# Per-slot variants of the indirect row gather in the windowed edge passes (plain, bf16 view, bounds-checked, byte view)

A Trainium2 kernel in raw Bass, reviewed for correctness before it was run.

## The reference

~~~python
import numpy as np
import jax
import jax.numpy as jnp
def _softmax(x, axis=-1):
    return jax.nn.softmax(x, axis=axis)
def _gelu(x):
    return jax.nn.gelu(x, approximate=True)
def _silu(x):
    return jax.nn.silu(x)
def _sigmoid(x):
    return jax.nn.sigmoid(x)
def _layernorm(x, axis=-1, eps=1e-05):
    m = jnp.mean(x, axis=axis, keepdims=True)
    v = jnp.var(x, axis=axis, keepdims=True)
    return (x - m) / jnp.sqrt(v + eps)
def _scatter_add(tgt, idx, src, axis=0):
    return tgt.at[idx].add(src)
def _segment_sum(src, seg, n):
    return jax.ops.segment_sum(src, seg, n)
kernel_name = 'mk_gnn_resnorm_d2_gnn_r8_042810'
def setup_inputs(seed: int=0):
    np.random.seed(seed)
    _w = jnp.asarray
    def _rec_inputs():
        import jax
        import jax.numpy as jnp
        _gk = jax.random.key(seed)
        x = -0.0001006 + 1 * jax.random.normal(jax.random.fold_in(_gk, 1), (12500, 96), jnp.float32)
        _s = jax.random.randint(jax.random.fold_in(_gk, 2), (200000,), 0, 12500, jnp.int32)
        _d = jax.random.randint(jax.random.fold_in(_gk, 3), (200000,), 0, 12500, jnp.int32)
        _loop = jnp.arange(12500, dtype=jnp.int32)
        src = jnp.concatenate([_s, _d, _loop])
        dst = jnp.concatenate([_d, _s, _loop])
        _o = jnp.argsort(dst, stable=True)
        src = src[_o]
        dst = dst[_o]
        edge_attr_4 = 0.000714719 + 1.00021 * jax.random.normal(jax.random.fold_in(_gk, 11), (412500, 4), jnp.float32)
        edge_weight1 = 0.000614103 + 0.999867 * jax.random.normal(jax.random.fold_in(_gk, 13), (412500, 1), jnp.float32)
        return (x, src, dst, edge_attr_4, edge_weight1)
    x, src, dst, edge_attr_4, edge_weight1 = _rec_inputs()
    def _L0_gnn_setup():
        import jax, jax.numpy as jnp
        import numpy as np
        N = 6250
        E = 100000
        C = 96
        def _lin_params(key, fan_in, fan_out):
            k1, k2 = jax.random.split(key)
            bound = 1.0 / np.sqrt(fan_in)
            W = jax.random.uniform(k1, (fan_in, fan_out), minval=-bound, maxval=bound, dtype=jnp.float32)
            b = jax.random.uniform(k2, (fan_out,), minval=-bound, maxval=bound, dtype=jnp.float32)
            return (W, b)
        def _gine_conv(x, src, dst, e, W1, b1, W2, b2):
            msg = jax.nn.relu(x[src] + e)
            agg = jax.ops.segment_sum(msg, dst, num_segments=x.shape[0])
            h = x + agg
            h = jax.nn.relu(h @ W1 + b1)
            h = jax.nn.relu(h @ W2 + b2)
            return h
        key = jax.random.key(seed)
        ks = jax.random.split(key, 10)
        x = jax.random.normal(ks[0], (N, C), dtype=jnp.float32)
        edge_index = jax.random.randint(ks[1], (2, E), 0, N, dtype=jnp.int64)
        edge_attr = jax.random.normal(ks[2], (E, 1), dtype=jnp.float32)
        W_l0, b_l0 = _lin_params(ks[3], 1, C)
        W_l1, b_l1 = _lin_params(ks[4], C, C)
        W00, b00 = _lin_params(ks[5], C, C)
        W01, b01 = _lin_params(ks[6], C, C)
        W10, b10 = _lin_params(ks[7], C, C)
        W11, b11 = _lin_params(ks[8], C, C)
        return {'x': x, 'edge_index': edge_index, 'edge_attr': edge_attr, 'W_l0': W_l0, 'b_l0': b_l0, 'W_l1': W_l1, 'b_l1': b_l1, 'W00': W00, 'b00': b00, 'W01': W01, 'b01': b01, 'W10': W10, 'b10': b10, 'W11': W11, 'b11': b11}
    _L0_gnn_all = _L0_gnn_setup()
    _L0_gnn_in = {k: v for k, v in _L0_gnn_all.items() if k in ('W_l0', 'b_l0', 'W_l1', 'b_l1', 'W00', 'b00', 'W01', 'b01', 'W10', 'b10', 'W11', 'b11')}
    del _L0_gnn_all
    def _L1_gnn_setup():
        import jax, jax.numpy as jnp
        import numpy as np
        EPS = 1e-05
        def _mlp(h, W, b, gamma, beta):
            h = jax.nn.relu(h @ W + b)
            mu = jnp.mean(h, axis=0)
            var = jnp.mean(jnp.square(h - mu), axis=0)
            return gamma * (h - mu) * jax.lax.rsqrt(var + EPS) + beta
        key = jax.random.key(seed)
        ks = jax.random.split(key, 10)
        N, E, C_in, C_out, E_dim = (6250, 100000, 96, 96, 4)
        x = jax.random.normal(ks[0], (N, C_in), dtype=jnp.float32)
        edge_index = jax.random.randint(ks[1], (2, E), 0, N, dtype=jnp.int64)
        edge_attr = jax.random.normal(ks[2], (E, E_dim), dtype=jnp.float32)
        s = lambda fan_in: 1.0 / np.sqrt(fan_in)
        W_node = jax.random.uniform(ks[3], (C_in, C_out), jnp.float32, -s(C_in), s(C_in))
        b_node = jnp.zeros((C_out,), jnp.float32)
        g_node = jnp.ones((C_out,), jnp.float32)
        beta_node = jnp.zeros((C_out,), jnp.float32)
        W_edge = jax.random.uniform(ks[4], (E_dim, C_out), jnp.float32, -s(E_dim), s(E_dim))
        b_edge = jnp.zeros((C_out,), jnp.float32)
        g_edge = jnp.ones((C_out,), jnp.float32)
        beta_edge = jnp.zeros((C_out,), jnp.float32)
        M_in = 2 * C_in + C_out
        W_msg = jax.random.uniform(ks[5], (M_in, C_out), jnp.float32, -s(M_in), s(M_in))
        b_msg = jnp.zeros((C_out,), jnp.float32)
        g_msg = jnp.ones((C_out,), jnp.float32)
        beta_msg = jnp.zeros((C_out,), jnp.float32)
        return dict(x=x, edge_index=edge_index, edge_attr=edge_attr, W_node=W_node, b_node=b_node, g_node=g_node, beta_node=beta_node, W_edge=W_edge, b_edge=b_edge, g_edge=g_edge, beta_edge=beta_edge, W_msg=W_msg, b_msg=b_msg, g_msg=g_msg, beta_msg=beta_msg)
    _L1_gnn_all = _L1_gnn_setup()
    _L1_gnn_in = {k: v for k, v in _L1_gnn_all.items() if k in ('W_node', 'b_node', 'g_node', 'beta_node', 'W_edge', 'b_edge', 'g_edge', 'beta_edge', 'W_msg', 'b_msg', 'g_msg', 'beta_msg')}
    del _L1_gnn_all
    return {'x': x, 'src': src, 'dst': dst, 'edge_attr_4': edge_attr_4, 'edge_weight1': edge_weight1, 'L0_gnn_W_l0': _L0_gnn_in['W_l0'], 'L0_gnn_b_l0': _L0_gnn_in['b_l0'], 'L0_gnn_W_l1': _L0_gnn_in['W_l1'], 'L0_gnn_b_l1': _L0_gnn_in['b_l1'], 'L0_gnn_W00': _L0_gnn_in['W00'], 'L0_gnn_b00': _L0_gnn_in['b00'], 'L0_gnn_W01': _L0_gnn_in['W01'], 'L0_gnn_b01': _L0_gnn_in['b01'], 'L0_gnn_W10': _L0_gnn_in['W10'], 'L0_gnn_b10': _L0_gnn_in['b10'], 'L0_gnn_W11': _L0_gnn_in['W11'], 'L0_gnn_b11': _L0_gnn_in['b11'], 'L1_gnn_W_node': _L1_gnn_in['W_node'], 'L1_gnn_b_node': _L1_gnn_in['b_node'], 'L1_gnn_g_node': _L1_gnn_in['g_node'], 'L1_gnn_beta_node': _L1_gnn_in['beta_node'], 'L1_gnn_W_edge': _L1_gnn_in['W_edge'], 'L1_gnn_b_edge': _L1_gnn_in['b_edge'], 'L1_gnn_g_edge': _L1_gnn_in['g_edge'], 'L1_gnn_beta_edge': _L1_gnn_in['beta_edge'], 'L1_gnn_W_msg': _L1_gnn_in['W_msg'], 'L1_gnn_b_msg': _L1_gnn_in['b_msg'], 'L1_gnn_g_msg': _L1_gnn_in['g_msg'], 'L1_gnn_beta_msg': _L1_gnn_in['beta_msg']}
def reference(x, src, dst, edge_attr_4, edge_weight1, L0_gnn_W_l0, L0_gnn_b_l0, L0_gnn_W_l1, L0_gnn_b_l1, L0_gnn_W00, L0_gnn_b00, L0_gnn_W01, L0_gnn_b01, L0_gnn_W10, L0_gnn_b10, L0_gnn_W11, L0_gnn_b11, L1_gnn_W_node, L1_gnn_b_node, L1_gnn_g_node, L1_gnn_beta_node, L1_gnn_W_edge, L1_gnn_b_edge, L1_gnn_g_edge, L1_gnn_beta_edge, L1_gnn_W_msg, L1_gnn_b_msg, L1_gnn_g_msg, L1_gnn_beta_msg):
    import jax
    import jax.numpy as jnp
    def _L0_gnn_ref(x, edge_index, edge_attr, W_l0, b_l0, W_l1, b_l1, W00, b00, W01, b01, W10, b10, W11, b11):
        import jax, jax.numpy as jnp
        import numpy as np
        N = 6250
        E = 100000
        C = 96
        def _lin_params(key, fan_in, fan_out):
            k1, k2 = jax.random.split(key)
            bound = 1.0 / np.sqrt(fan_in)
            W = jax.random.uniform(k1, (fan_in, fan_out), minval=-bound, maxval=bound, dtype=jnp.float32)
            b = jax.random.uniform(k2, (fan_out,), minval=-bound, maxval=bound, dtype=jnp.float32)
            return (W, b)
        def _gine_conv(x, src, dst, e, W1, b1, W2, b2):
            msg = jax.nn.relu(x[src] + e)
            agg = jax.ops.segment_sum(msg, dst, num_segments=x.shape[0])
            h = x + agg
            h = jax.nn.relu(h @ W1 + b1)
            h = jax.nn.relu(h @ W2 + b2)
            return h
        src, dst = (edge_index[0], edge_index[1])
        e = jax.nn.relu(edge_attr @ W_l0 + b_l0) @ W_l1 + b_l1
        h = _gine_conv(x, src, dst, e, W00, b00, W01, b01)
        h = jax.nn.relu(h)
        h = _gine_conv(h, src, dst, e, W10, b10, W11, b11)
        h = jax.nn.relu(h)
        return h
    def _L1_gnn_ref(x, edge_index, edge_attr, W_node, b_node, g_node, beta_node, W_edge, b_edge, g_edge, beta_edge, W_msg, b_msg, g_msg, beta_msg):
        import jax, jax.numpy as jnp
        import numpy as np
        EPS = 1e-05
        def _mlp(h, W, b, gamma, beta):
            h = jax.nn.relu(h @ W + b)
            mu = jnp.mean(h, axis=0)
            var = jnp.mean(jnp.square(h - mu), axis=0)
            return gamma * (h - mu) * jax.lax.rsqrt(var + EPS) + beta
        node_feat = _mlp(x, W_node, b_node, g_node, beta_node)
        edge_feat = _mlp(edge_attr, W_edge, b_edge, g_edge, beta_edge)
        row, col = (edge_index[0], edge_index[1])
        message = jnp.concatenate([x[row], x[col], edge_feat], axis=1)
        message = _mlp(message, W_msg, b_msg, g_msg, beta_msg)
        agg = jax.ops.segment_sum(message, col, num_segments=node_feat.shape[0])
        return agg + node_feat
    edge_index = jnp.stack([src, dst])
    x = _layernorm(x + _L0_gnn_ref(x, edge_index, edge_weight1, L0_gnn_W_l0, L0_gnn_b_l0, L0_gnn_W_l1, L0_gnn_b_l1, L0_gnn_W00, L0_gnn_b00, L0_gnn_W01, L0_gnn_b01, L0_gnn_W10, L0_gnn_b10, L0_gnn_W11, L0_gnn_b11), axis=-1)
    x = _layernorm(x + _L1_gnn_ref(x, edge_index, edge_attr_4, L1_gnn_W_node, L1_gnn_b_node, L1_gnn_g_node, L1_gnn_beta_node, L1_gnn_W_edge, L1_gnn_b_edge, L1_gnn_g_edge, L1_gnn_beta_edge, L1_gnn_W_msg, L1_gnn_b_msg, L1_gnn_g_msg, L1_gnn_beta_msg), axis=-1)
    return x
_drawn_inputs = setup_inputs
def setup_inputs(seed=0):
    import zlib
    import numpy as np
    out = dict(_drawn_inputs(seed))
    spreads = {'L1_gnn_b_node': (0.0, 0.1),
     'L1_gnn_g_node': (1.0, 0.6),
     'L1_gnn_beta_node': (0.0, 0.633),
     'L1_gnn_b_edge': (0.0, 0.1),
     'L1_gnn_g_edge': (1.0, 0.2),
     'L1_gnn_beta_edge': (0.0, 0.1),
     'L1_gnn_b_msg': (0.0, 0.1),
     'L1_gnn_g_msg': (1.0, 0.2),
     'L1_gnn_beta_msg': (0.0, 0.1)}
    factors = {'L0_gnn_b00': 3.708, 'L0_gnn_b10': 8.0, 'L0_gnn_b11': 8.0}
    for name, (base, spread) in spreads.items():
        noise = np.random.default_rng([zlib.crc32(name.encode()), seed]).standard_normal(out[name].shape)
        drawn = base * np.exp(spread * noise) if base else spread * noise
        out[name] = jnp.asarray(drawn.astype(out[name].dtype))
    for name, factor in factors.items():
        out[name] = (out[name] * factor).astype(out[name].dtype)
    return out
~~~

## The kernel before

This version passed the check below.

Parts that the change does not touch are left out, as marked.

~~~python
from contextlib import ExitStack
import concourse.bass as bass
from concourse import mybir
F32 = mybir.dt.float32
BF16 = mybir.dt.bfloat16
I32 = mybir.dt.int32
ALU = mybir.AluOpType
ACT = mybir.ActivationFunctionType
AX_X = mybir.AxisListType.X
P = 128
T = 26
W = 112
R = 32
CH = 4
CHUNKS = [(t, min(CH, T - t)) for t in range(0, T, CH)]
NC_ = len(CHUNKS)
V = 4
U = 2
LEAD = 2
EARLY = 2
NB = 4
Q = V * NC_
QH = U * NC_
NODE_TILES = 2
UN = 10
EPS = 1e-5
def slabs_of(edges):
    return -(-edges // (T * P * V)) * V
def inner_steps(n, npad, slabs):
    halves, step = slabs // U, NODE_TILES * P
    steps = min((n * (halves - 1) // halves - P) // step, npad // step, halves - 1)
    return max(steps // (V // U) * (V // U), 0)
GROUPS = [(c, c) for c in range(NC_)]
def group_tiles(g):
    first, last = GROUPS[g]
    return CHUNKS[first][0], sum(CHUNKS[last])
def need(eng, sem, count):
    if not isinstance(count, int) or count > 0:
        eng.wait_ge(sem, count)
def opening(k):
    return isinstance(k, int) and k == 0
def repeat(eng, n, body):
    body(0)
    if n > 1:
        with eng.Fori(1, n) as k:
            body(k)
def phases(eng, iters, start, body):
    body(0, 0)
    for lo, hi, late in ((1, start, 0), (start, min(start + 1, iters), 1), (start + 1, iters, 2)):
        if lo < hi:
            with eng.Fori(lo, hi) as k:
                body(k, late)
class Marks:
    def __init__(self, sem, *names):
        self.sem, self.names = sem, names
    def of(self, ins):
        ins.then_inc(self.sem, 1)
    def wait(self, eng, name, i):
        eng.wait_ge(self.sem, len(self.names) * i + self.names.index(name) + 1)
def staged(eng, iters, width, plan, ahead=None, start=None, side=()):
    parts = V // U
    half = width // parts
# ... lines 63 to 69 left out
    def body(k, late):
        if ahead:
            ahead(k)
        for q in range(width):
            beside(k, late, q)
            for lag, stage in plan:
                if q >= lag:
                    stage(k, q - lag)
                elif not opening(k):
                    stage(k - 1, q - lag + width)
    phases(eng, iters, iters if start is None else start, body)
    for place, stage in side:
        if place >= half and start < iters:
# ... lines 83 to 90 left out
def gnn_kernel(nc, a, out):
    NPAD, C = a["x_rows"].shape
    N = a["nodes"]
    E = a["edges"]
    S = slabs_of(E)
    ITERS = S // V
    STEP = NODE_TILES * P
    STEPS = NPAD // STEP
    TILES = NPAD // P
    EPAD = S * T * P
    C1 = C + 1
    D = a["ea_nat"].shape[0]
    KW = a["w_hid0"].shape[0]
    KE = a["w_hid1"].shape[0]
    HEADS = S * NC_
    COLS = EPAD // P
    PAIRS = V // U
    FIRST = ITERS - inner_steps(N, NPAD, S) // PAIRS
    PIECE = COLS // ITERS
    assert STEPS % UN == 0 and COLS % ITERS == 0 and S <= P and N < NPAD and C + R <= P
    ctx = ExitStack()
    with ctx:
        def sb(name, shape, dt=F32, where=ctx):
            return where.enter_context(nc.sbuf_tensor(name, shape, dt))
        stage = [0]
        def pools(where, **banks):
            stage[0] += 1
            return {n: [where.enter_context(nc.psum_tensor(f"ps{stage[0]}_{n}{i}", [P, 512], F32)) for i in range(k)]
                    for n, k in banks.items()}
        class Sems(dict):
# ... lines 121 to 123 left out
            def __missing__(self, n):
                self[n] = nc.alloc_semaphore(f"{self.block}_{n}")
                return self[n]
            def clear(self):
                nc.clear_and_free_semaphores(list(self.values()))
                nc.all_engine_barrier()
        sums = sb("sums", [C + 2, NPAD])
        rel = sb("rel", [P, S * T])
        head_i = sb("head_i", [1, HEADS], I32)
# ... lines 133 to 145 left out
        w_e1 = sb("w_e1", [C, C])
        w_conv = [[sb(f"w_conv{l}_{i}", [C1, C]) for i in range(2)] for l in range(2)]
        b_conv = [[sb(f"b_conv{l}_{i}", [C, 1]) for i in range(2)] for l in range(2)]
        w_wide = sb("w_wide", [C1, 3 * C])
        w_msg_e = sb("w_msg_e", [C, C])
        b_msg = sb("b_msg", [1, C])
        c_all = sb("c_all", [P, C])
        acc = [sb(f"acc{i}", [P, NODE_TILES * C]) for i in range(2)]
        gb_edge = sb("gb_edge", [C, 2])
        gb_msg = sb("gb_msg", [C, 2])
        gb_node = sb("gb_node", [P, 2 * C])
        w_fin = sb("w_fin", [C + 2, C])
        node_g = sb("node_g", [P, C])
        node_b = sb("node_b", [P, C])
        is_node = sb("is_node", [P, TILES])
        sumsq = sb("sumsq", [P, C])
        slab_mv = sb("slab_mv", [C, S * 2])
        tmp = sb("tmp", [P, 16])
        lift = sb("lift", [C, C + 2])
        slab_sum = sb("slab_sum", [C, S])
        h1_rows = nc.dram_tensor("h1_rows", (NPAD, C), F32, kind="Internal").ap()
        p_rows = nc.dram_tensor("p_rows", (NPAD, C), F32, kind="Internal").ap()
        q_rows = nc.dram_tensor("q_rows", (NPAD, C), F32, kind="Internal").ap()
        w_parts = nc.dram_tensor("w_parts", (4, EPAD), BF16, kind="Internal").ap()
        ea_parts = nc.dram_tensor("ea_parts", (3 * D + 1, EPAD), BF16, kind="Internal").ap()
        nf_rows = nc.dram_tensor("nf_rows", (NPAD, C), F32, kind="Internal").ap()
        w_hid0_rows = nc.dram_tensor("w_hid0_rows", (KW, C), BF16, kind="Internal").ap()
        near = nc.dram_tensor("near", (S, T * P), BF16, kind="Internal").ap()
        early_idx = [sb(f"early_idx{j}", [P, T], I32) for j in range(V)]
        early_got = [sb(f"early_got{j}", [P, T * C]) for j in range(EARLY)]
        next_pass = {p: {f"idx{j}": nc.alloc_semaphore(f"{p}_idx{j}") for j in range(V)} for p in ("last", "conv1")}
        early = {n: nc.alloc_semaphore(f"early_{n}") for j in range(EARLY) for n in (f"got{j}{g}" for g in range(len(GROUPS)))}
        early |= {n: nc.alloc_semaphore(f"early_{n}") for n in ("const", "cols", "nearout", *(f"idx{j}" for j in range(V)))}
        consts = [(ident, a["ident"]), (node_row, a["node_row"]), (first, a["first"]), (is_node, a["is_node"]),
                  (w_e0, a["w_e0"]),
                  (w_msg_e, a["w_msg_e"]), (b_msg, a["b_msg"]), (gb_edge, a["gb_edge"]),
                  (gb_msg, a["gb_msg"]), (w_wide, a["w_wide"]),
                  (gb_node, a["gb_node"].to_broadcast([P, 2 * C]))]
        for l in range(2):
            for i in range(2):
                consts += [(w_conv[l][i], a[f"w_conv{l}_{i}"]), (b_conv[l][i], a[f"b_conv{l}_{i}"])]
        def load_slab_idx(sp, to, slab, sem):
            sp.dma_start(to[:], a["src_t"][bass.ds(slab, 1)].rearrange("s p t -> (s p) t")).then_inc(sem, 16)
        def gather(gp, table, to, index, t, sem):
            gp.indirect_dma_start(to[:, t * C:(t + 1) * C], None, table, bass.IndirectOffsetOnAxis(index[:, t:t + 1], 0)).then_inc(sem, 16)
        def chain(eng, sem):
            count = [0]
            def go(ins):
                count[0] += 1
                ins.then_inc(sem, 1)
                return count[0]
            def done():
                eng.wait_ge(sem, count[0])
            return go, done
        def split(go, done, v, x, parts):
            for i, part in enumerate(parts):
                go(v.tensor_copy(part, x))
                done()
                if i < 2:
                    go(v.tensor_tensor(x, x, part, ALU.subtract))
                    done()
        class Preparation:
            def __init__(self, where):
                self.dst_i = sb("dst_i", [P, S * T], I32, where)
                self.dst_n = sb("dst_n", [S, T * P], I32, where)
                self.near_f = sb("near_f", [S, T * P], F32, where)
                self.inside = sb("inside", [P, T * P], BF16, where)
                self.heads = sb("heads", [1, HEADS], I32, where)
                self.heads_s = sb("heads_s", [S, NC_], I32, where)
                self.head_s = sb("head_s", [S, NC_], F32, where)
                self.head_f = sb("head_f", [1, HEADS], F32, where)
                self.base_f = sb("base_f", [1, S], F32, where)
                self.due = sb("due", [1, S], F32, where)
                self.ahead = sb("ahead", [1, S], F32, where)
                self.near_b = sb("near_b", [S, T * P], BF16, where)
            def gathers(self, gp, s):
                for j in range(EARLY):
                    gp.wait_ge(early[f"idx{j}"], 16)
                    for g in range(len(GROUPS)):
                        for t in range(*group_tiles(g)):
                            gather(gp, a["x_rows"], early_got[j], early_idx[j], t, early[f"got{j}{g}"])
            def loads(self, sp, s):
                dst_i, dst_n, heads, heads_s, due = self.dst_i, self.dst_n, self.heads, self.heads_s, self.due
                for j in range(V):
                    load_slab_idx(sp, early_idx[j], j, early[f"idx{j}"])
                sp.dma_start(heads[:], a["heads"]).then_inc(s["set_heads"], 16)
                sp.dma_start(heads_s[:], a["heads_s"]).then_inc(s["set_heads"], 16)
                sp.dma_start(due[:], a["due"]).then_inc(s["set_heads"], 16)
                sp.dma_start(dst_i[:], a["dst_t"]).then_inc(s["set_dst"], 16)
                sp.dma_start(dst_n[:], a["dst_n"]).then_inc(s["set_near"], 16)
            def store_near(self, sp, s):
# ... lines 237 to 252 left out
            def windows(self, v, s, base_bank, count_bank):
# ... lines 254 to 287 left out
                for c, (t0, nt) in enumerate(CHUNKS):
                    go(v.tensor_scalar(near_f[:, t0 * P:(t0 + nt) * P], dst_n[:, t0 * P:(t0 + nt) * P],
                                       head_s[:, c:c + 1], None, ALU.subtract))
                done()
                v.tensor_copy(near_b[:], near_f[:]).then_inc(s["set_near"], 16)
# ... lines 293 to 297 left out
                done()
                go(v.tensor_scalar(tmp[0:1, 4:5], tmp[0:1, 4:5], tmp[0:1, 5:6], None, ALU.subtract))
                go(v.tensor_scalar(tmp[0:1, 6:7], tmp[0:1, 6:7], tmp[0:1, 7:8], None, ALU.subtract))
                done()
                go(v.tensor_scalar(tmp[0:1, 2:3], tmp[0:1, 4:5], tmp[0:1, 6:7], float(2 * E), ALU.add, ALU.is_equal))
# ... lines 303 to 309 left out
        def edge_pass(name, table, y=None, split_edges=False, stats=False, last=False):
            K = KE + 1 if last else KW
            HC = C + R if last else C
            M = C1 if last else C
            with ExitStack() as st:
                if split_edges:
# ... lines 316 to 326 left out
                    with ExitStack() as place:
                        prep = Preparation(place)
                idx = early_idx
                got = early_got + [sb(f"{name}_got{j}", [P, T * C], F32, st) for j in range(EARLY, V)]
                AT = 64 if stats else 0
                row = [sb(f"{name}_row{r}", [AT + K, T * P], BF16, st) for r in range(U)]
                hid = [sb(f"{name}_hid{i}", [P, CH * P], F32, st) for i in range(2)]
                msg = [sb(f"{name}_msg{i}", [P, CH * C], F32, st) for i in range(2)] if last else None
                part = [sb(f"{name}_part{i}", [P, 3 * CH * C1], BF16, st) for i in range(NB)]
                folded = sb(f"{name}_folded", [W, C1], F32, st)
# ... lines 337 to 349 left out
                WIDE, TW = 2 * NODE_TILES * C, 2 * NODE_TILES
# ... lines 351 to 366 left out
                if not last:
                    z = sb(f"{name}_z", [C1, STEP], F32, st)
                    END = STEPS - inner_steps(N, NPAD, S)
                    assert END % 2 == 0 and 2 * STEP <= 512
                    def end_part(at, n, parts=P):
                        return [got[V - 1 - w][0:parts, at:at + n] for w in range(END // 2)]
                    z_end, rows_end = end_part(0, 2 * STEP, C1), end_part(2 * STEP, 2 * WIDE)
                    if stats:
# ... lines 375 to 395 left out
                s.update(early if split_edges else next_pass[name])
                following = None if last else next_pass["conv1" if split_edges else "last"]
                block = st.enter_context(nc.Block())
                NEAR = 3
# ... lines 400 to 403 left out
                def load_rows(sp, r, slab):
# ... lines 405 to 408 left out
                    if last:
                        sp.dma_start(row[r][KE:KE + 1, :], near[bass.ds(slab, 1), :]).then_inc(s[f"row{r}"], 16)
                    if stats:
                        for i in range(3):
                            n = 3 * D + 1
                            sp.dma_start(srow[r][i * n:(i + 1) * n, :], ea_parts[:, at]).then_inc(s[f"srow{r}"], 16)
                ROWS = 16 * (4 if last else 3)
# ... lines 416 to 483 left out
                def batch_statistics(v, slab, q, b, n):
# ... lines 485 to 490 left out
                    if c == NC_ - 1:
# ... lines 492 to 495 left out
                        v.wait_ge(s["flush"], slab + 1)
                        v.tensor_copy(slab_mv[:, bass.ds(slab * 2, 2)], mv1[:]).then_inc(s["keep"], 1)
                def add_gathered(v, j, q, b, n):
                    t0, nt = CHUNKS[q % NC_]
                    v.wait_ge(s["pre"], n + 1)
                    at = ps["pre"][b][:, 0:nt * C]
                    v.tensor_tensor(at, at, got[j][:, t0 * C:(t0 + nt) * C], ALU.add).then_inc(s["add"], 1)
                def add_squares(v, q, b, n):
                    nt = CHUNKS[q % NC_][1]
# ... lines 505 to 507 left out
                def prepare(v):
# ... lines 509 to 533 left out
                    if split_edges:
# ... lines 535 to 542 left out
                        for x, m, to in ((hid_f[0], pick[0], w_hid0[:]), (hid_f[1], pick[1], w_hid1[0:KE, 0:C])):
                            K = x.shape[0]
# ... lines 545 to 605 left out
                START = max(1, ITERS - STEPS // PAIRS) if last else FIRST
# ... lines 607 to 614 left out
                def node_y(i):
                    return y[:, bass.ds(i * (NODE_TILES * C), NODE_TILES * C)]
                def store_rows(act, i, table, tile):
                    act.dma_start(table[node_cols(i), :].rearrange("(t p) c -> p t c", p=P),
                                  tile.rearrange("p (t c) -> p t c", c=C)).then_inc(s["n_out"], 16)
# ... lines 620 to 763 left out
                def end_y(w):
                    at = end_at(w) // P * C
                    return y[:, at:at + WIDE]
                def end_rows(table, w, tiles):
                    at = end_at(w)
                    return table[at:at + tiles * P, :].rearrange("(t p) c -> p t c", p=P)
                def rows_of(x, tiles):
                    return x[:, 0:tiles * C].rearrange("p (t c) -> p t c", c=C)
                ENDS = range(0 if last else END // 2)
# ... lines 773 to 849 left out
                def vector_end(v):
# ... lines 851 to 886 left out
                    add_end(v, sq_end, acc[1], s["e_sq"], 1, s["e_acc1"])
                def add_end(eng, x, to, ready, each, sem):
                    n = 0
                    for w in ENDS:
                        eng.wait_ge(ready, each * (w + 1))
                        for h in range(2):
                            need(eng, sem, n)
                            eng.tensor_tensor(to[:], to[:], x[w][:, h * NODE_TILES * C:(h + 1) * NODE_TILES * C],
                                              ALU.add).then_inc(sem, 1)
                            n += 1
                    eng.wait_ge(sem, n)
                def sync_end(sp):
                    if split_edges:
# ... lines 900 to 904 left out
                        return
                    sp.dma_start(p_rows[NPAD - 1:NPAD, :], none[:]).then_inc(s["pad"], 16)
                    for w in ENDS:
                        sp.wait_ge(s["e_rows"], 2 * (w + 1))
                        full = TW - (1 if w == len(ENDS) - 1 else 0)
                        sp.dma_start(end_rows(p_rows, w, full), rows_of(rows_end[w], full)).then_inc(s["e_out"], 16)
                        if full < TW:
                            sp.dma_start(p_rows[NPAD - P:NPAD - 1, :], rows_end[w][0:P - 1, full * C:TW * C]).then_inc(s["e_out"], 16)
                    for w in ENDS:
                        sp.wait_ge(s["e_rf"], TW * (w + 1))
# ... lines 915 to 918 left out
                def gpsimd_end(gp):
                    if stats:
                        gp.wait_ge(s["e_a"], len(ENDS))
                        gp.memset(sums[0:C, NPAD - END * STEP:NPAD], 0.0).then_inc(s["e_clear"], 1)
                        gp.wait_ge(s["e_clear"], 1)
                def end_steps(eng):
# ... lines 925 to 929 left out
                def node_steps(eng, lo, summed):
# ... lines 931 to 939 left out
                    if eng is nc.tensor and not last:
                        for sem, count in summed:
                            eng.wait_ge(sem, count)
                        eng.nop(nofuse=True)
                    if stages and lo < STEPS:
# ... lines 945 to 947 left out
                def sync_windows(sp):
                    def free(sem, k, j):
                        if not opening(k) or j >= U:
                            sp.wait_ge(s[sem], Q * k + NC_ * (j - U + 1))
                            sp.nop(nofuse=True)
                    def landed(k, j):
                        for g in range(len(GROUPS)):
                            t0, t1 = group_tiles(g)
                            sp.wait_ge(s[f"got{j}{g}"], 16 * (t1 - t0) * k)
                            sp.nop(nofuse=True)
                    def slab_idx(k, j):
# ... lines 959 to 961 left out
                    def next_idx(k, j, final):
# ... lines 963 to 967 left out
                        elif not last:
                            landed(k + 1, j + LEAD - V)
                            load_slab_idx(sp, idx[j + LEAD - V], j + LEAD - V, following[f"idx{j + LEAD - V}"])
                    def slab_rows(k, j):
                        r = j % U
# ... lines 973 to 976 left out
                        if last:
                            free("pre", k, j)
                            _, firsts = nc.values_load_multi_w_load_instructions(
                                head_i[0:1, bass.ds((k * V + j) * NC_, NC_)], engines=(mybir.EngineType.SP,), min_val=0, max_val=N - R,
                                skip_runtime_bounds_check_because="head_i is clamped where it is made")
                            for c, h in enumerate(firsts):
                                sp.dma_start(w_q[r][C:C + R, c * C:(c + 1) * C], q_rows[bass.ds(h, R), :]).then_inc(s[f"q{r}"], 16)
                    if not split_edges:
                        for j in range(V - LEAD, V):
                            load_idx(sp, j, j)
                    def body(k, late, final=False):
                        if split_edges:
                            load_piece(sp, k)
# ... lines 990 to 1005 left out
                def load_piece(sp, k):
# ... lines 1007 to 1009 left out
                    sp.dma_start(e_f[:].rearrange("p (d i) -> p d i", d=D),
                                 a["ea_nat"][:, :, bass.ds(k * PIECE, PIECE)].rearrange("d p i -> p d i")).then_inc(s["ef"], 16)
                def store_parts(sp, k):
                    sp.wait_ge(s["estep"], k + 1)
                    sp.nop(nofuse=True)
                    for i in range(3):
                        sp.dma_start(ea_parts[i * D:(i + 1) * D, :].rearrange("d (p i) -> p d i", p=P)[:, :, bass.ds(k * PIECE, PIECE)],
                                     e_p[:, i * D * PIECE:(i + 1) * D * PIECE].rearrange("p (d i) -> p d i", d=D)
                                     ).then_inc(s["eout"], 16)
                def copy_piece(act, k):
                    act.wait_ge(s["ef"], 16 * (k + 1))
                    need(act, s["estep"], k)
                    act.copy(ps["e"][0][:, 0:D * PIECE], e_f[:]).then_inc(s["ecopy"], 1)
                def split_piece(v, k):
                    v.wait_ge(s["ecopy"], k + 1)
                    need(v, s["eout"], 48 * k)
                    n = D * PIECE
                    rest = ps["e"][0][:, 0:n]
                    for i in range(3):
                        part = e_p[:, i * n:(i + 1) * n]
                        ins = v.tensor_copy(part, rest)
                        ins.then_inc(s["estep"] if i == 2 else s["ecut"], 1)
                        if i < 2:
                            v.wait_ge(s["ecut"], 4 * k + 2 * i + 1)
                            v.tensor_tensor(rest, rest, part, ALU.subtract).then_inc(s["ecut"], 1)
                            v.wait_ge(s["ecut"], 4 * k + 2 * i + 2)
                def gpsimd_windows(gp):
                    def close(k, q, i):
                        if i == 0:
                            sem, count = "seg", Q * k + q - 4 - (6 if opening(k) else 0)
                        elif i == 2:
                            sem, count = "pre", Q * k + q - 1 - (4 if opening(k) else 0)
                        else:
                            return
                        if not opening(k) or count > 0:
                            gp.wait_ge(s[sem], count)
                            gp.nop(nofuse=True)
                    def body(k, near=False):
                        for j in range(V):
                            for g, (_, end) in enumerate(GROUPS):
                                if not opening(k):
                                    gp.wait_ge(s["add"], Q * (k - 1) + NC_ * j + end + 1)
                                if g == 0:
                                    gp.wait_ge(s[f"idx{j}"], 16 * (k + 1))
                                gp.nop(nofuse=True)
                                if split_edges and opening(k) and j < EARLY:
                                    continue
                                for i, t in enumerate(range(*group_tiles(g))):
                                    if near:
                                        close(k, NC_ * j + g, i)
                                    gather(gp, table, got[j], idx[j], t, s[f"got{j}{g}"])
                    body(0, near=not split_edges)
                    if split_edges:
                        with gp.Fori(1, NEAR) as k:
                            body(k)
                    with gp.Fori(NEAR if split_edges else 1, ITERS) as k:
                        body(k, near=True)
                def tensor_windows(pe):
                    def hidden_rows(k, q):
                        j, c, _, _ = chunk(q)
                        r = j % U
                        if c == 0:
                            pe.wait_ge(s[f"row{r}"], ROWS * (turn(k, j) + 1))
                        hidden(pe, r, q, Q * k + q)
                        if stats:
                            if c == 0:
                                pe.wait_ge(s[f"srow{r}"], 48 * (turn(k, j) + 1))
                            features(pe, r, q, q % 2, Q * k + q, left(k, q))
                    def pre(k, q):
                        j, c, t0, nt = chunk(q)
                        pe.wait_ge(s["rhid"], Q * k + q + 1)
                        need(pe, s["part2"], left(k, q))
                        if last:
                            pe.wait_ge(s["hot_t"], Q * k + q + 1)
                            if c == 0:
                                pe.wait_ge(s[f"qc{j % U}"], turn(k, j) + 1)
                        for t in range(nt):
                            mm = pe.matmul(ps["pre"][q % 2][:, t * C:(t + 1) * C], hid[q % 2][0:P if last else C1, t * P:(t + 1) * P],
                                           w_q[j % U][:, c * C:(c + 1) * C] if last else w_e0[:], start=True, stop=True)
                        mm.then_inc(s["pre"], 1)
                    def segment(k, q):
                        j, c, t0, nt = chunk(q)
                        r = j % U
                        if c == 0:
                            need(pe, s[f"win{r}"], turn(k, j))
                        pe.wait_ge(s["part2"], Q * k + q + 1)
                        pe.wait_ge(s["hot"], Q * k + q + 1)
                        for t in range(nt):
                            mm = sum_tile(pe, ps["win"][r], hot[q % 2], q, t, t0 + t == 0, t0 + t == T - 1)
                        mm.then_inc(s["seg"], 1)
                    def turn_window(k, q):
                        j, c, _, _ = chunk(q)
                        if c == NC_ - 1:
                            pe.wait_ge(s["wsum"], k * V + j + 1)
                            pe.transpose(turned[j % U][0:M, :], folded[:, 0:M], ident[0:W, 0:W]).then_inc(s["turned"], 1)
                    def summed(i):
# ... lines 1106 to 1109 left out
                def scalar_windows(act):
# ... lines 1111 to 1117 left out
                    if last:
                        plan += [(1, lambda k, q: square_message(act, q, q % 2, Q * k + q, left(k, q)))]
                    staged(act, ITERS, Q, plan, ahead=(lambda k: copy_piece(act, k)) if split_edges else None,
                           start=START, side=node_stages(act))
                def vector_windows(v):
                    def near_rows(k, q):
# ... lines 1124 to 1126 left out
                        v.tensor_scalar(hid[q % 2][C:C + R, 0:nt * P], ps["hid"][0][C:C + R, 0:nt * P],
                                        0.0, None, ALU.is_equal).then_inc(s["hot_t"], 1)
                    def fold_window(k, q):
                        j, c, _, _ = chunk(q)
# ... lines 1131 to 1136 left out
                    def add_window(k, q):
                        j, c, _, _ = chunk(q)
                        if c < NC_ - 1:
                            return
                        b = v.value_load(base_i[0:1, bass.ds(k * V + j, 1)], min_val=0, max_val=N - W)
                        r = j % U
                        v.wait_ge(s["turned"], k * V + j + 1)
                        need(v, s[f"win{1 - r}"], turn(k, j) + r)
                        at = sums[0:M, bass.ds(b, W)]
                        if last:
                            v.tensor_reduce(slab_sum[:, bass.ds(k * V + j, 1)], turned[r][0:C, :], AX_X, ALU.add).then_inc(s["ssum"], 1)
                        v.tensor_tensor(at, at, turned[r][0:M, :], ALU.add).then_inc(s[f"win{r}"], 1)
                    def one_hot(k, q):
                        j, _, t0, nt = chunk(q)
                        need(v, s["seg"], left(k, q))
                        v.tensor_tensor(hot[q % 2][:, 0:nt * W].rearrange("p (t w) -> p t w", w=W),
                                        iota[:, 0:W].unsqueeze(1).to_broadcast([P, nt, W]),
                                        rel[:, bass.ds((k * V + j) * T + t0, nt)].unsqueeze(2).to_broadcast([P, nt, W]),
                                        ALU.is_equal).then_inc(s["hot"], 1)
                    def add_rows(k, q):
                        j, c, _, _ = chunk(q)
                        for g, (start, _) in enumerate(GROUPS):
                            if c == start:
                                t0, t1 = group_tiles(g)
                                v.wait_ge(s[f"got{j}{g}"], 16 * (t1 - t0) * (k + 1))
                        add_gathered(v, j, q, q % 2, Q * k + q)
                    def add_constants(k, q):
# ... lines 1164 to 1178 left out
                    if last:
                        plan += [(0, add_constants), (2, lambda k, q: add_squares(v, q, q % 2, Q * k + q))]
                    staged(v, ITERS, Q, plan, ahead=(lambda k: split_piece(v, k)) if split_edges else None,
                           start=START, side=node_stages(v))
                NW = TILES
                def sync_general(sp):
# ... lines 1185 to 1194 left out
                    def body(k):
                        if not opening(k):
                            sp.wait_ge(s["slab"], k)
                            sp.nop(nofuse=True)
                        load_slab_idx(sp, idx[0], k, s["gidx"])
                        load_rows(sp, 0, k)
                    if split_edges:
                        for j in range(V):
                            sp.wait_ge(s[f"idx{j}"], 16)
                        for j in range(EARLY):
                            for g in range(len(GROUPS)):
                                t0, t1 = group_tiles(g)
                                sp.wait_ge(s[f"got{j}{g}"], 16 * (t1 - t0))
                    sp.nop(nofuse=True)
                    repeat(sp, S, body)
                def gpsimd_general(gp):
                    def body(k):
# ... lines 1212 to 1216 left out
                        for t in range(T):
                            gather(gp, table, got[0], idx[0], t, s["ggot"])
                            if last:
                                gather(gp, q_rows, got[1], q_idx, t, s["qgot"])
                    repeat(gp, S, body)
                def tensor_general(pe):
# ... lines 1223 to 1260 left out
                def vector_general(v):
                    if split_edges:
                        repeat(v, ITERS, lambda k: split_piece(v, k))
                    def body(k):
                        need(v, s["slab"], k)
                        v.tensor_scalar(dst[:], rel[:, bass.ds(k * T, T)], base_all[:, bass.ds(k, 1)], None,
                                        ALU.add).then_inc(s["dst"], 1)
                        v.wait_ge(s["dst"], k + 1)
                        if last:
                            v.tensor_scalar(q_idx[:], dst[:], 0.0, None, ALU.max).then_inc(s["qidx"], 1)
                        for c, (t0, nt) in enumerate(CHUNKS):
                            n = k * NC_ + c
# ... lines 1273 to 1279 left out
                            if last:
                                if c == 0:
                                    v.wait_ge(s["qgot"], 16 * T * (k + 1))
                                at = got[0][:, t0 * C:(t0 + nt) * C]
                                v.tensor_tensor(at, at, got[1][:, t0 * C:(t0 + nt) * C], ALU.add).then_inc(s["qadd"], 1)
                                v.wait_ge(s["qadd"], 2 * n + 1)
                                at3 = at.rearrange("p (t c) -> p t c", c=C)
# ... lines 1287 to 1310 left out
                def both(eng, windows, general):
# ... lines 1312 to 1314 left out
                    def in_general():
# ... lines 1316 to 1320 left out
                        if stats and eng is nc.sync:
                            eng.dma_start(p_rows[NPAD - 1:NPAD, :], none[:]).then_inc(s["pad"], 16)
                            eng.wait_ge(s["pad"], 16)
                    flag = eng.value_load(fits[:], min_val=0, max_val=1)
# ... lines 1325 to 1335 left out
                def _(sp):
                    if split_edges:
                        prep.loads(sp, s)
                        sp.dma_start(w_f[:], a["w_nat"].rearrange("o p i -> (o p) i")).then_inc(s["wf"], 16)
                        for to, src in hid_loads:
                            sp.dma_start(to[:], src).then_inc(s["hf"], 16)
                        prep.store_near(sp, s)
                        for to, src in consts:
                            sp.dma_start(to[:], src).then_inc(s["const"], 16)
                        sp.wait_ge(s["nearout"], 16)
                        sp.wait_ge(s["set_fits"], 1)
# ... lines 1347 to 1361 left out
                def _(pe):
                    if split_edges:
                        prep.products(pe, s, base_bank, count_bank)
                    if last:
                        pe.wait_ge(s["f_in"], 2)
                        pe.matmul(ps["f"][0][:, 0:C], spread[:], w_msg_e[:], start=True, stop=False)
                        pe.matmul(ps["f"][0][:, 0:C], ones[0:1, :], b_msg[:], start=False, stop=True).then_inc(s["f_pe"], 1)
                        pe.wait_ge(s["t_in"], 1)
                        pe.matmul(ps["tot"][0][:, 0:2 * C], ones[:], tot[:], start=True, stop=True).then_inc(s["t_pe"], 1)
# ... lines 1371 to 1425 left out
        def finish(y):
            BANK, BANKS, TURN = 5, 4, 10
            ON_POOL, LAST_POOL, LAST_DVE = 5, 3, 3
            GS, PAIRS_OF = TILES // BANK, TURN // BANK
            HS = TILES // TURN
            assert TILES % TURN == 0 and BANK * C <= 512
            with ExitStack() as st:
# ... lines 1433 to 1461 left out
                def _(pe):
                    pe.matmul(ps["sq"][0][0:C, 0:1], sumsq[:], ones[:, 0:1], start=True, stop=True).then_inc(s["sq"], 1)
                    pe.wait_ge(s["f_in"], 2)
                    pe.matmul(ps["f"][0][0:C + 2, 0:C], lift[:], ident[0:C, 0:C], start=True, stop=False)
                    pe.matmul(ps["f"][0][0:C + 2, 0:C], one_b[:], node_b[0:1, :], start=False, stop=True).then_inc(s["f_pe"], 1)
                    pe.wait_ge(s["w"], 1)
                    for g in range(GS):
# ... lines 1469 to 1559 left out
def kernel(x, src, dst, edge_attr_4, edge_weight1, **w):
# ... lines 1561 to 1563 left out
    N, C = x.shape
    E = src.shape[0]
    S = slabs_of(E)
    EPAD = S * T * P
    NPAD = -(-N // (UN * NODE_TILES * P)) * UN * NODE_TILES * P
# ... lines 1569 to 1576 left out
    def parts_of(W, b):
        return np.tile(np.concatenate([W, W, W, b]), (3, 1))
    D = edge_attr_4.shape[1]
# ... lines 1580 to 1590 left out
    arrays = {
# ... lines 1592 to 1604 left out
        "node_row": np.tile(np.arange(P, dtype=f32), (P, 1)),
        "is_node": (np.arange(NPAD) < N).astype(f32).reshape(-1, P).T,
        "first": np.tile(np.arange(0, NPAD, P, dtype=f32), (P, 1)),
# ... lines 1608 to 1627 left out
    aps = {n: nc.dram_tensor(n, v.shape, mybir.dt.from_np(v.dtype), kind="ExternalInput").ap() for n, v in arrays.items()}
    out = nc.dram_tensor("out", (NPAD, C), F32, kind="ExternalOutput").ap()
# ... lines 1630 to 1633 left out
~~~

## The change

The windowed edge passes fetch each slab's source rows with one indirect DMA per 128 edges, issued from GpSimd. The change gives each of the four slab slots its own form of that gather: plain fp32, the same bytes viewed as bf16, fp32 with a bounds check that skips out-of-range rows, and the same bytes viewed as uint8. All four move the same 384-byte rows into the same columns of `got[j]` and raise the same semaphores. The forms can therefore be compared side by side in one run while the result stays unchanged.

~~~diff
--- before.py
+++ after.py
@@ -3,8 +3,9 @@
 from concourse import mybir
 F32 = mybir.dt.float32
 BF16 = mybir.dt.bfloat16
 I32 = mybir.dt.int32
+U8 = mybir.dt.uint8
 ALU = mybir.AluOpType
 ACT = mybir.ActivationFunctionType
 AX_X = mybir.AxisListType.X
 P = 128
@@ -187,8 +188,18 @@
         def load_slab_idx(sp, to, slab, sem):
             sp.dma_start(to[:], a["src_t"][bass.ds(slab, 1)].rearrange("s p t -> (s p) t")).then_inc(sem, 16)
         def gather(gp, table, to, index, t, sem):
             gp.indirect_dma_start(to[:, t * C:(t + 1) * C], None, table, bass.IndirectOffsetOnAxis(index[:, t:t + 1], 0)).then_inc(sem, 16)
+        def gather_halves(gp, table, to, index, t, sem):
+            gp.indirect_dma_start(to[:, t * C:(t + 1) * C].bitcast(BF16), None, table.bitcast(BF16),
+                                  bass.IndirectOffsetOnAxis(index[:, t:t + 1], 0)).then_inc(sem, 16)
+        def gather_checked(gp, table, to, index, t, sem):
+            gp.indirect_dma_start(to[:, t * C:(t + 1) * C], None, table, bass.IndirectOffsetOnAxis(index[:, t:t + 1], 0),
+                                  bounds_check=NPAD - 1, oob_is_err=False).then_inc(sem, 16)
+        def gather_bytes(gp, table, to, index, t, sem):
+            gp.indirect_dma_start(to[:, t * C:(t + 1) * C].bitcast(U8), None, table.bitcast(U8),
+                                  bass.IndirectOffsetOnAxis(index[:, t:t + 1], 0)).then_inc(sem, 16)
+        form = [gather, gather_halves, gather_checked, gather_bytes]
         def chain(eng, sem):
             count = [0]
             def go(ins):
                 count[0] += 1
@@ -1056,9 +1067,9 @@
                                     continue
                                 for i, t in enumerate(range(*group_tiles(g))):
                                     if near:
                                         close(k, NC_ * j + g, i)
-                                    gather(gp, table, got[j], idx[j], t, s[f"got{j}{g}"])
+                                    form[j](gp, table, got[j], idx[j], t, s[f"got{j}{g}"])
                     body(0, near=not split_edges)
                     if split_edges:
                         with gp.Fori(1, NEAR) as k:
                             body(k)
~~~

## The check

The check is the build for the chip, then a run in the instruction-level simulator with its race detector on. The run must end, and the outputs must be finite and agree with the reference within bounds. The ways it can end:

A. it passes
B. a data race: two accesses to the same memory (SBUF, PSUM or DRAM) that nothing orders, a PSUM bank conflict among them
C. a semaphore race: a wait that different increments can meet, or an increment or clear that is not ordered with a wait and can change what the wait sees
D. deadlock or hang: instructions wait on each other for ever, whether the build finds the cycle, the simulator stops, or the run times out
E. NaN or inf turns up in an output or on the way
F. wrong values: finite, but they differ from the reference by more than the check allows
G. a read of memory that was never written or still holds another tile's data, or an access out of bounds
H. the build refuses the kernel: no space, an operand or instruction that the hardware rules do not allow, or a check of the builder such as low-precision accumulation
I. the chip stops the program with an error

## The review, before the run

**Sizes.** E = 412500 and a slab holds 26·128 = 3328 edges, so S = 124, ITERS = 31 and NPAD = 12800. A gathered row is 96 fp32 = 384 bytes, which is 192 bf16 or 384 uint8. On both sides the last dimension is contiguous, so each view still names one run per row.

**Semaphores.** Every form ends in `.then_inc(sem, 16)` on the same `got{j}{g}`. A group of four tiles gives 64 per slab and the last group of two gives 32. The reader waits for `16 * (t1 - t0) * (k + 1)` in `add_rows`, and `landed` waits for `16 * (t1 - t0) * k`. In the first pass at k = 0, slots 0 and 1 are skipped, and `prep.gathers` supplies their increments with the plain form. Nothing changes in count or order.

**Reuse of `got[j]`.** The wait `gp.wait_ge(s["add"], Q * (k - 1) + NC_ * j + end + 1)` stands before each group as before. Index tiles are still guarded by `idx{j}`, and `slab_idx` and `next_idx` still wait on landed gathers. A bitcast slice covers exactly the bytes of `to[:, t * C:(t + 1) * C]`, so neighbouring groups do not overlap. No new race or wait cycle follows.

**Addressing of the views.** `table.bitcast(BF16)` should be [12800, 192] and `table.bitcast(U8)` [12800, 384]. The axis-0 step in bytes stays 384 if the offset scale is taken from the view that is passed, which is the AP the call receives. If the scale kept C = 96 elements, slots 1 and 3 would fetch wrong rows. The `to` slice starts at t·384 bytes, aligned for any of the dtypes. Source and destination dtypes agree in each form, so there is no DMA cast; GpSimd would be the right issuer for one anyway, by the Trainium skill's page "DMA: Bandwidth & Descriptors".

**Bounds check.** `bounds_check=NPAD - 1` matters only if an index reaches it or if its unit is not the row index. Padding is 412672 − 412500 = 172 edges, assuming it sits at the end, all in slab 123, which is slot 3. Slot 2 therefore holds only real sources below 12500, and inclusive or exclusive makes no difference. No row is skipped, so no `got[2]` row stays unwritten. If the limit becomes a register for each call, 26 calls in each traced body could strain register allocation; a constant kept once per engine would not.

**Numerics of the bf16 view.** This place deserves the least trust. The low half of an fp32 word is close to random. Read as bf16, its exponent field is all ones in about 1 of 256 cases. One slab in slot 1 has 26·128·96 = 319488 low halves, so about 1250 look like NaN or inf. A byte copy does not care, and the data is fp32 again when `add_gathered` reads it. A simulator that tests DMA operands for finite values in their declared dtype would stop at the first slot-1 gather, which is k = 1 of the first pass. If values passed through fp32 on the way, a quieted NaN would alter one low mantissa bit, which is harmless. The uint8 form has no such patterns.

**Build.** The remaining doubts are whether `bitcast` accepts a change of element size on a DRAM AP and on a column slice, and whether the indirect DMA accepts one-byte elements. Both innermost dimensions are unit-step and whole words, which is the easy case.

**Unchanged.** PSUM banks, `sums`, the general path (still plain `gather`) and the early gathers are untouched.

The forms are equivalent byte for byte. What remains is tool acceptance and a possible finiteness test on the bf16 view.

A 0.54, B 0.02, C 0.01, D 0.02, E 0.16, F 0.05, G 0.04, H 0.15, I 0.01

Forecast: A.

## The result

The version produced NaN or inf.

~~~text
NonfiniteError: in_x_rows has 51 nan elements, 0.20751953125% of the runs that the gather moves
~~~

## The repair

A later version passed the same check. Against the failing version:

~~~diff
--- before.py
+++ after.py
@@ -183,28 +183,28 @@
                   (gb_msg, a["gb_msg"]), (w_wide, a["w_wide"]),
                   (gb_node, a["gb_node"].to_broadcast([P, 2 * C]))]
         for l in range(2):
             for i in range(2):
                 consts += [(w_conv[l][i], a[f"w_conv{l}_{i}"]), (b_conv[l][i], a[f"b_conv{l}_{i}"])]
         def load_slab_idx(sp, to, slab, sem):
             sp.dma_start(to[:], a["src_t"][bass.ds(slab, 1)].rearrange("s p t -> (s p) t")).then_inc(sem, 16)
         def gather(gp, table, to, index, t, sem):
             gp.indirect_dma_start(to[:, t * C:(t + 1) * C], None, table, bass.IndirectOffsetOnAxis(index[:, t:t + 1], 0)).then_inc(sem, 16)
-        def gather_halves(gp, table, to, index, t, sem):
-            gp.indirect_dma_start(to[:, t * C:(t + 1) * C].bitcast(BF16), None, table.bitcast(BF16),
+        def gather_words(gp, table, to, index, t, sem):
+            gp.indirect_dma_start(to[:, t * C:(t + 1) * C].bitcast(I32), None, table.bitcast(I32),
                                   bass.IndirectOffsetOnAxis(index[:, t:t + 1], 0)).then_inc(sem, 16)
         def gather_checked(gp, table, to, index, t, sem):
             gp.indirect_dma_start(to[:, t * C:(t + 1) * C], None, table, bass.IndirectOffsetOnAxis(index[:, t:t + 1], 0),
                                   bounds_check=NPAD - 1, oob_is_err=False).then_inc(sem, 16)
         def gather_bytes(gp, table, to, index, t, sem):
             gp.indirect_dma_start(to[:, t * C:(t + 1) * C].bitcast(U8), None, table.bitcast(U8),
                                   bass.IndirectOffsetOnAxis(index[:, t:t + 1], 0)).then_inc(sem, 16)
-        form = [gather, gather_halves, gather_checked, gather_bytes]
+        form = [gather, gather_words, gather_checked, gather_bytes]
         def chain(eng, sem):
             count = [0]
             def go(ins):
                 count[0] += 1
                 ins.then_inc(sem, 1)
                 return count[0]
             def done():
                 eng.wait_ge(sem, count[0])
             return go, done
~~~

## Why

**The lines at fault.** `gather_halves` passes `table.bitcast(BF16)` as source and `to[:, t * C:(t + 1) * C].bitcast(BF16)` as destination. `form = [gather, gather_halves, gather_checked, gather_bytes]` gives that form to slot 1. The table holds fp32 numbers. Each fp32 word is read as two bf16 values: the upper half, which is a coarse form of the number, and the lower half, which is sixteen low mantissa bits.

**The arithmetic.** An upper half of a finite fp32 number is a finite bf16, because both formats share the eight exponent bits. A lower half has mantissa bits where bf16 keeps its exponent. For nearly random bits, all eight are ones in 1 case of 256, and the seven bits below are then non-zero in 127 of 128 cases, which is a NaN.

One gather moves 128 rows of 192 bf16, or 24576 elements, of which 12288 are lower halves. The expected count is 12288 / 256 · 127/128, about 48. The tool reports 51 NaN elements, and 51 / 24576 is exactly 0.20751953125 %. The percentage therefore fits one gather of 128 rows at the bf16 width.

**The order of events.** The message names `in_x_rows`, so the gather belongs to a pass whose table is the input rows. In the pass with `split_edges`, the line `if split_edges and opening(k) and j < EARLY` skips slots 0 and 1 at k = 0. `prep.gathers` has already fetched those slabs with the plain `gather`. Slot 1 thus uses `gather_halves` first at k = 1. With about 48 NaNs expected per gather, its first gather should already trip the check. The message does not give the trip or tile.

**The repair.** It replaces `gather_halves` by `gather_words`, with `bitcast(I32)` on both sides, and puts that name into `form`. An int32 has no NaN or inf pattern, and the 96 words of a row are the same 384 bytes. These are the only lines it changes, so they decide.

The repair corrects the declared dtype rather than the data: the code intends the same bytes to arrive under either view. Nothing shown says that the gathered fp32 values would have been wrong. In that sense it removes the pattern the check objects to; it mends no damage.

`gather_checked`, `gather_bytes`, the plain `gather`, the semaphores and the waits have nothing to do with the fault. They stand unchanged in the version that passed. That pass also shows that the tools accept the uint8 view and the bounds check.

**Not settled.** The evidence does not show whether a smaller share of NaNs would also stop the run, nor whether an inf alone would. Whether the bf16 gather would have given the right result with the check off was not run.

## On a chip

Probably only the checker objects. The Trainium skill's page "DMA: Bandwidth & Descriptors" describes the default transfer as a memcpy and a cast as a source dtype that differs from the destination dtype; here both sides are bf16, so the bytes should arrive unchanged and be read as fp32 again. No chip run of this gather is shown.

## The review in hindsight

The review named the cause and chose another letter. It worked out that one low half in 256 has an all-ones exponent, counted about 1250 such patterns in a slab, and wrote that a simulator testing DMA operands in their declared dtype "would stop at the first slot-1 gather, which is k = 1 of the first pass". It gave E 0.16 and A 0.54.

What went wrong is the weight put on "A byte copy does not care". Nothing shown contradicts that sentence, but it answers whether the data survives, while the open question was whether the check looks at the operand. The review left that question to chance, although case E is worded "in an output or on the way" and so covers values that never reach an output. Its own count made the condition all but certain to arise: about 1250 patterns in a slab of 26 gathers is about 48 NaN or inf patterns expected in each slot-1 gather from the input rows, not a rare event. Once a finiteness test on operands was thought possible, nothing in the code stood between it and a stop.

The doubts about `bitcast` on a DRAM view and about one-byte elements were fair before the run. The later pass closed them for the uint8 and int32 views. The 24576 elements that follow from the message's count and percentage also indicate that the bf16 view was built and that the gather's rows held 192 elements each.

## What to carry to other kernels

When a copy views fp32 bytes as a narrower float, count the patterns that become NaN: for bf16 it is about 1 in 256 of the low halves where those bits are close to random, so a sizeable transfer of such data should be expected to hold some. The simulator tested a gather's source in its declared dtype and stopped, although the fp32 data itself was not at fault. If bytes are only to be moved under another view, use the same integer dtype on both sides: the version with int32 and uint8 views passed.
